# A change to a kernel

A Trainium2 kernel in raw Bass. Each change is traced through the code before it is run; then its result is given, and at the end why.

## The inputs

From the reference program:

~~~python
kernel_name = 'mk_audio_tower_d1_tok_audfeat1024_r4_31e672'
~~~

The reference program's inputs, by name, type and shape:

~~~text
x: float32 [32, 375, 80]
L0_tok_W1: float32 [640, 256]
L0_tok_b1: float32 [256]
L0_tok_W2: float32 [256, 256]
L0_tok_b2: float32 [256]
L0_tok_gamma: float32 [256]
L0_tok_beta: float32 [256]
L0_attn_kernel: float32 [3, 16, 256, 64]
L0_attn_WO: float32 [1, 1024, 256]
L0_ffn_shared_up: float32 [1, 256, 1024]
L0_ffn_shared_down: float32 [1, 1024, 256]
L0_ffn_routed_up: float32 [8, 256, 1024]
L0_ffn_routed_down: float32 [8, 1024, 256]
L0_ffn_router_w: float32 [256, 8]
~~~

## The kernel

This version passes the check below. Parts that the changes do not touch are left out, as marked.

~~~python
from contextlib import ExitStack
import concourse.bass as bass
from concourse import mybir
ALU = mybir.AluOpType
ACT = mybir.ActivationFunctionType
F32 = mybir.dt.float32
F32R = mybir.dt.float32r
I32 = mybir.dt.int32
U32 = mybir.dt.uint32
AX = mybir.AxisListType.X
P = 128
EPS = 1e-5
HI, LO = 0, 1
PASSES = ((HI, HI), (HI, LO), (LO, HI))
class Chain:
    def __init__(self, eng, sem, start=0):
        self.eng, self.sem, self.start, self.n = eng, sem, start, 0
    def then(self, ins):
        self.n += 1
        ins.then_inc(self.sem, 1)
        self.eng.wait_ge(self.sem, self.start + self.n)
def ge(eng, s, value):
    if not (isinstance(value, int) and value <= 0):
        eng.wait_ge(s, value)
# ... lines 25 to 39 left out
def audio_tower_kernel(nc, x, W1, b1, W2, b2, gamma, beta, qkv_w, WO, sh_up, sh_down, rt_up, rt_down, router_w, out):
    B, L, D = x.shape
    STRIDE, FRAMES = 4, 8
    KF = STRIDE * D
    SL = 1 + (L + STRIDE - (L - FRAMES) % STRIDE - FRAMES) // STRIDE
    FG = SL + 1
    TP = SL
    HD = W2.shape[1]
    MC = HD // P
    GB = 4
    NG = B // GB
    N = GB * TP
    R = 124
    C = N // R
    NC = NG * C
    PITCH = C * P
    assert C * R == N and W2.shape[1] == 2 * P
    _, H, _, DH = qkv_w.shape
    NJ = H // 2
    SCALE = 1.0 / (DH * DH * H)
# ... lines 60 to 70 stand in the diff
        def ps(c, name, shape, dt=F32):
            return c.enter_context(nc.psum_tensor(name, shape, dt))
        def sem(c, name):
            return c.enter_context(nc.semaphore(name))
# ... lines 75 to 77 left out
        ident = sb(ctx, "ident", [P, P])
        zero_c = sb(ctx, "zero_c", [P, 1])
        unit_c = sb(ctx, "unit_c", [P, 1])
        half3_c = sb(ctx, "half3_c", [P, 1])
        root_consts = lambda n: (unit_c[0:n, 0:1], half3_c[0:n, 0:1])
# ... lines 83 to 90 stand in the diff
            return h_s[0:R, bass.ds(g, 1), :, :].rearrange("p o m n -> p (o m n)")[:, lo:hi]
        def h_chunk(g, c):
            return h_rows(g, c * HD, (c + 1) * HD)
        with ExitStack() as c:
# ... lines 95 to 97 left out
            raw_s = sb(c, "raw_s", [P, 7, HD])
            raw_w = sb(c, "raw_w", [P, 4096])
            w1 = sb(c, "w1", [P, 2, 5, HD], F32R)
# ... lines 101 to 112 left out
            tr_ps = ps(c, "tr_ps", [P, 2, 4, P])
# ... lines 114 to 193 left out
            def _(pool):
# ... lines 195 to 197 left out
                pool.memset(ident[:, :], 0.0).then_inc(ident_zero, 1)
# ... lines 199 to 256 left out
            def _(act):
# ... lines 258 to 281 left out
                for i, part in enumerate(W_PARTS):
                    act.wait_ge(w_in[i], 32 if i == 1 else 16)
                    for q in part:
                        to = w1[:, HI, q, :] if q < 5 else w2[:, HI, q - 5, :]
                        act.activation(to, raw_s[:, q, :], ACT.Copy).then_inc(w_hi, 1)
# ... lines 287 to 303 left out
            def _(dve):
                def turned_lo(g, b):
                    dve.wait_ge(grp_hi, g * GB + (b + 1))
                    dve.tensor_tensor(grp[g % 2][:, LO, :, b, 0:FG], tr_ps[:, b % 2, 0:3, 0:FG],
                                      grp[g % 2][:, HI, :, b, 0:FG], ALU.subtract).then_inc(grp_lo, 1)
                def split1(g, m):
                    ge(dve, l2_done, g * MC)
                    dve.wait_ge(l1_relu, g * MC + (m + 1))
                    dve.tensor_copy(t1s[:, HI, m, :], t1[:, m, :]).then_inc(l1_hi, 1)
# ... lines 313 to 326 left out
                for q in range(7):
                    dve.wait_ge(w_hi, q + 1)
                    to, hi_part = ((w1[:, i, q, :] if q < 5 else w2[:, i, q - 5, :]) for i in (LO, HI))
                    dve.tensor_tensor(to, raw_s[:, q, :], hi_part, ALU.subtract).then_inc(w_lo, 1)
# ... lines 331 to 381 left out
        rank = sb(ctx, "rank", small)
# ... lines 383 to 387 left out
        next_row = sb(ctx, "next_row", [R, E])
        numbers = sb(ctx, "numbers", [R, E])
# ... lines 390 to 395 left out
        filled = [sem(ctx, "filled_act"), sem(ctx, "filled_dve")]
        taken = [sem(ctx, "taken_act"), sem(ctx, "taken_dve")]
# ... lines 398 to 403 stand in the diff
        kept = sem(ctx, "kept")
        turned_there = sem(ctx, "turned_there")
# ... lines 406 to 413 left out
        cleared = sem(ctx, "cleared")
# ... lines 415 to 423 left out
        with ExitStack() as c:
            NU = 2 * NJ
            VW = 2 * P
# ... lines 427 to 436 left out
            zeros = sb(c, "zeros", [P, 2 * HD], F32R)
# ... lines 438 to 458 left out
            def tiles(kind):
# ... lines 460 to 469 left out
            SERIES = {"start": ["p10", "p11", "z10", "z11", "q0", "k0"], "drain": ["z20", "z21", "logits", "rank"]}
            SERIES.update({kind: tiles(kind) for kind in ("first", "middle", "last")})
            def number(g, tile, back=0):
                bank = bank_of(tile)
                series = {kind: [t for t in ts if bank_of(t) == bank] for kind, ts in SERIES.items()}
                size = {kind: len(ts) for kind, ts in series.items()}
                before = size["start"] + size["first"]
                if not isinstance(g, int):
                    return (g - 1) * size["middle"] + (before + series["middle"].index(tile) + 1 - back * size["middle"])
                g -= back
                if g < 0:
                    return series["start"].index(tile) + 1
                if g == 0:
                    return size["start"] + series["first"].index(tile) + 1
                if g < NG - 1:
                    return before + (g - 1) * size["middle"] + series["middle"].index(tile) + 1
                before += (NG - 2) * size["middle"]
                if g == NG - 1:
                    return before + series["last"].index(tile) + 1
                return before + size["last"] + series["drain"].index(tile) + 1
# ... lines 490 to 492 left out
            def rows_tile(pe, g, r, n):
# ... lines 494 to 496 left out
                for c in range(lo, hi):
                    for m in range(MC):
                        at = (c - lo) * HD + m * P
# ... lines 500 to 507 left out
            def logits_tile(pe, g, n):
                pe.wait_ge(taken[0], number(g, "z20"))
# ... lines 510 to 547 left out
            def moments(dve, g, i, n):
                ge(dve, ln[i]["chain"], n * LN_STEPS)
                for c in range(C):
# ... lines 551 to 553 left out
                    if i == 0 and c in (0, 2):
                        dve.wait_ge(taken[0], number(g, "p1%d" % (c // 2)))
# ... lines 556 to 558 left out
            def spread(dve, i, n):
# ... lines 560 to 567 left out
                dve.tensor_scalar(row_t[i][:, :], row_mv[i][:, :, 1], EPS, None, ALU.add).then_inc(ln[i]["chain"], 1)
                dve.wait_ge(ln[i]["chain"], n * LN_STEPS + 3)
                seed(dve, row_r[i][:, :], row_t[i][:, :]).then_inc(ln[i]["chain"], 1)
            def root(eng, i, n, steps=range(1, ROOT_STEPS)):
                for step in steps:
                    eng.wait_ge(ln[i]["chain"], n * LN_STEPS + 3 + step)
                    newton(eng, step, row_r[i][:, :], row_h[i][:, :], row_t[i][:, :], root_consts(R)).then_inc(ln[i]["chain"], 1)
            def normalise(dve, g, i, n, to):
                dve.wait_ge(ln[i]["chain"], n * LN_STEPS + LN_STEPS)
                if to is x_rows and not (isinstance(n, int) and n == 0):
                    dve.wait_ge(scattered, n * (2 * C * 16))
                    dve.wait_ge(filled[1], number(g, "z21", back=1))
# ... lines 580 to 584 left out
            def lo(dve, g, i, m, n):
                dve.wait_ge(ln[i]["hi"], n * MC + (m + 1))
                to, z = (xg, split2)[i], pj_ps[:, m, 0:N]
                dve.tensor_tensor(to[:, LO, m, :], z, to[:, HI, m, :], ALU.subtract).then_inc(taken[m], 1)
            def handed(dve, g):
                for m in range(MC):
                    dve.wait_ge(taken[m], number(g, "z2%d" % m))
                dve.sem_inc(split_done, 1)
            def keep(dve, n, x):
                dve.wait_ge(ln[1]["out"], n + 1)
                dve.tensor_tensor(h_rows(n), h_rows(n), x[:, :, :].rearrange("p c n -> p (c n)"), ALU.add).then_inc(kept, 1)
# ... lines 596 to 598 left out
            wide = lambda a: a.unsqueeze(2).broadcast_to(small)
            def route(dve, n, step, at=None):
# ... lines 601 to 629 left out
                elif step == "masks":
                    every = numbers[:, :].unsqueeze(1).broadcast_to(small)
# ... lines 632 to 634 left out
                elif step == "both":
                    dve.tensor_tensor(both[:, 0:C, :], mask[:, 0, :, :], mask[:, 1, :, :], ALU.add).then_inc(masks_done, 1)
# ... lines 637 to 643 left out
                elif step == "slots":
                    dve.tensor_reduce(slot_f[:, :, :], pick[:, :, :, :], AX, ALU.add).then_inc(slots_known, 1)
# ... lines 646 to 649 left out
            def take_ranks(dve, g, n):
                dve.wait_ge(filled[1], number(g, "rank"))
                route(dve, n, "rank", pj_ps[0:R, 1, 0:(C + 1) * E])
                dve.wait_ge(r_chain, n * R_STEPS + 10)
                dve.tensor_tensor(next_row[:, :], next_row[:, :], pj_ps[0:R, 1, C * E:(C + 1) * E], ALU.add
                                  ).then_inc(taken[1], 1)
            def take_logits(dve, g, n):
                dve.wait_ge(filled[1], number(g, "logits"))
                route(dve, n, "copy", pj_ps[0:R, 1, 0:C * 2 * E].rearrange("p (c s e) -> p c e s", c=C, s=2))
                dve.wait_ge(r_chain, n * R_STEPS + 1)
                dve.sem_inc(taken[1], 1)
            def scatter(pool, n, i, x):
# ... lines 662 to 668 stand in the diff
                    out=slots, out_offset=bass.IndirectOffsetOnAxis(ap=slot_now[:, k, c:c + 1], axis=0),
                    in_=x[:, c, :], in_offset=None).then_inc(scattered, 16)
            def load_split(sp, g):
                sp.dma_start(sx[:, :, :, :].rearrange("p s m n -> p s (m n)").bitcast(F32),
                             ln_out[bass.ds(g, 1)].rearrange("o p s n -> p (o s) n")).then_inc(sx_in, 16)
            def store_split(sp, n):
                sp.wait_ge(split_done, n + 1)
                sp.dma_start(ln_out[bass.ds(n, 1)].rearrange("o p s n -> p (o s) n"),
                             split2[:, :, :, :].rearrange("p s m n -> p s (m n)").bitcast(F32)).then_inc(stored, 16)
            def run(eng, start, group, drain):
# ... lines 679 to 686 left out
            def _(sp):
# ... lines 688 to 691 left out
                sp.dma_start(raw2[:, 2048:4096].rearrange("p (c n) -> p c n", c=FC),
                             sh_down[0].rearrange("(c p) n -> p c n", p=P)).then_inc(raw2_in, 16)
# ... lines 694 to 702 stand in the diff
            def _(pe):
                def v_tile(g, tile):
# ... lines 705 to 707 left out
                    for m in range(MC):
                        for dp, wp in PASSES:
                            at = m * 1024 + jj * VW
                            ins = pe.matmul(pj_ps[0:TP, b % 2, 0:VW], xg[:, dp, m, b * TP:(b + 1) * TP],
# ... lines 712 to 714 left out
                def qk_tile(g, tile):
# ... lines 716 to 718 left out
                    for m in range(MC):
                        for wp, dp in PASSES:
                            at = m * 2048 + t * 1024 + j * P
# ... lines 722 to 725 left out
                def scores(g, j):
                    for t in range(2):
                        pe.wait_ge(taken[t], number(g, "qk"[t] + str(j), back=0 if j else 1))
# ... lines 729 to 742 left out
                def values(g, j):
                    if j % 2 == 0:
                        for b in range(2, 4):
                            pe.wait_ge(taken[b % 2], number(g, "v%d%d" % (j // 2, b)))
                    pe.wait_ge(turned_out, g * NU + 2 * (j + 1))
                    ge(pe, o_lo, g * NJ + j)
                    for b in range(GB):
                        cols = slice(b * TP, (b + 1) * TP)
                        for h in range(2):
                            at = (j % 2) * P + h * DH
# ... lines 753 to 755 left out
                def output(g, j, cs=range(C)):
# ... lines 757 to 759 left out
                    for c in cs:
                        for k, (wp, dp) in enumerate(PASSES):
                            at = 2048 + j * HD
# ... lines 763 to 767 left out
                def group(g, behind, ahead):
                    V = {0: "00 01", 1: "02 03", 3: "10 11", 5: "12 13", 7: "20 21", 9: "22 23", 11: "30 31", 12: "32 33"}
                    for s in range(NU):
# ... lines 771 to 791 left out
                        if s == NU - 1 and ahead:
                            pe.wait_ge(taken[1], number(g, "z11"))
# ... lines 794 to 924 left out
            def _(dve):
# ... lines 926 to 936 left out
                def add(n):
                    dve.wait_ge(wo_done, n * NJ + NJ)
                    for i, (lo, hi) in enumerate(HALVES):
                        at = h_rows(n, lo * HD, hi * HD)
# ... lines 941 to 1046 left out
            def _(pool):
# ... lines 1048 to 1061 left out
                def start():
                    pool.memset(zeros[:, :].bitcast(F32), 0.0).then_inc(ring_zero, 1)
# ... lines 1064 to 1067 left out
                    pool.affine_select(out=before_w[:, :], in_=tri, compare_op=ALU.is_gt, fill=0.0, base=0,
                                       pattern=[[1, R]], channel_multiplier=-1).then_inc(tri_set, 1)
                    pool.wait_ge(rw_in, 16)
                    pool.tensor_tensor(rw_s[:, :, HI, :], rw[:, :, :], zero_c[:, 0:1].unsqueeze(2).broadcast_to([P, MC, E]),
# ... lines 1072 to 1077 stand in the diff
                with pool.Fori(2, NG - 1) as g:
                    group(g, True, True)
                group(NG - 1, True, False)
        raw_sh.close()
        with ExitStack() as c:
# ... lines 1083 to 1099 stand in the diff
            gelu_done = sem(c, "gelu_done")
            act_hi = sem(c, "act_hi")
            act_lo = sem(c, "act_lo")
            dn_done = sem(c, "dn_done")
            summed = sem(c, "summed")
# ... lines 1105 to 1110 left out
            rows_loaded = sem(c, "rows_loaded")
            xt_done = sem(c, "rxt_done")
# ... lines 1113 to 1124 stand in the diff
            out_done = sem(c, "out_done")
            block = c.enter_context(nc.Block())
            weights = (wB, wA)
            LN, LG = NG - 1, NG
# ... lines 1129 to 1146 stand in the diff
                for i in range(2 * C):
                    scatter(pool, LN, i, z_rows)
                def fetch(n, par, up, down):
                    w = weights[par]
                    pool.dma_start(raw[:, 0:2048].rearrange("p (c n) -> p c n", c=MC), up).then_inc(w_in, 16)
                    pool.dma_start(raw[:, 2048:4096].rearrange("p (c n) -> p c n", c=FC), down).then_inc(w_in, 16)
                    pool.wait_ge(w_in, n * 32)
                    if isinstance(n, int) and n == 1:
                        pool.wait_ge(dn_done, G1 * C)
                    else:
                        pool.wait_ge(rdn_done, 1 + tiles_before(pool, n - 1))
# ... lines 1158 to 1165 left out
                def fetch_expert(e, par):
                    fetch(e, par, rt_up[bass.ds(e, 1)].rearrange("o (c p) n -> p (o c) n", p=P),
                          rt_down[bass.ds(e, 1)].rearrange("o (c p) n -> p (o c) n", p=P))
# ... lines 1169 to 1171 left out
                pool.wait_ge(tiles_set, 1)
                with pool.Fori(1, E // 2) as i:
# ... lines 1174 to 1190 stand in the diff
                SPLIT = ((0, 112), (112, R))
                out_rows = out.rearrange("b s n -> (b s) n")
                def store_out(g, chunks=range(C)):
                    sp.wait_ge(combined, (g + 1) * C)
                    sp.wait_ge(summed, g * C + chunks[-1] + 1)
                    to = out_rows[g * N:(g + 1) * N, :].rearrange("(c p) n -> p c n", p=R)[:, chunks[0]:chunks[-1] + 1, :]
                    at = h_rows(g, chunks[0] * HD, (chunks[-1] + 1) * HD).rearrange("p (c n) -> p c n", n=HD)
                    for lo, hi in SPLIT:
                        sp.dma_start(to[lo:hi], at[lo:hi]).then_inc(out_done, 16)
                sp.dma_start(raw[:, 0:2048].rearrange("p (c n) -> p c n", c=MC),
                             rt_up[0].rearrange("(c p) n -> p c n", p=P)).then_inc(w0_in, 16)
                sp.dma_start(raw[:, 2048:4096].rearrange("p (c n) -> p c n", c=FC),
                             rt_down[0].rearrange("(c p) n -> p c n", p=P)).then_inc(w0_in, 16)
                sp.wait_ge(up_done, FC)
                load_split(sp, 1)
                store_split(sp, LN)
                for g in range(2, G1 + 1):
                    sp.wait_ge(up_done, g * FC)
                    load_split(sp, g)
# ... lines 1210 to 1225 stand in the diff
                    store_out(LN, range(c, c + 1))
                sp.wait_ge(out_done, (LN + C) * 32)
            @block.tensor
            def _(pe):
                def up(w, g, fs=range(FC)):
                    if fs[0] == 0:
                        pe.wait_ge(sx_in, (g + 1) * 16)
                    for f in fs:
                        if f >= 4 or not (isinstance(g, int) and g == 0):
                            pe.wait_ge(act_lo, g * FC + (f - 3))
                        k = 0
                        for m in range(MC):
                            for wp, dp in PASSES:
                                at = m * F + f * P
# ... lines 1240 to 1243 left out
                def down(w, g, cs=range(C)):
                    for c in cs:
                        if c == 2:
                            pe.wait_ge(summed, g * C + 1)
# ... lines 1248 to 1250 left out
                        for f in range(FC):
                            if c == 0:
                                pe.wait_ge(act_lo, g * FC + (f + 1))
                            for dp, wp in PASSES:
                                at = 2048 + f * HD
                                ins = pe.matmul(dn_chunk(c), act_s[:, dp, f, c * R:(c + 1) * R], w[:, wp, at:at + HD],
                                                start=(k == 0), stop=(k == 3 * FC - 1))
                                k += 1
                        ins.then_inc(dn_done, 1)
# ... lines 1260 to 1293 stand in the diff
                up(wA, 0, range(0, 5))
                back_tile(pe, LG, 1, 0, LN, z_rows)
                back_tile(pe, LG, 1, 1, LN, z_rows)
                up(wA, 0, range(5, 7))
                logits_tile(pe, LG, LN)
                up(wA, 0, range(7, FC))
                down(wA, 0, range(0, 1))
                rank_tile(pe, LG, LN)
                down(wA, 0, range(1, C))
                up(wA, 1)
                down(wA, 1)
# ... lines 1305 to 1310 stand in the diff
                pe.wait_ge(tiles_set, 1)
# ... lines 1312 to 1324 stand in the diff
                    up(wB, g)
                    down(wB, g)
            @block.scalar
            def _(act):
                def gelus(g, fs=range(FC)):
                    for f in fs:
# ... lines 1331 to 1342 stand in the diff
                gelus(0, range(0, 5))
                hi(act, LG, 1, 0, LN)
                hi(act, LG, 1, 1, LN)
                gelus(0, range(5, 7))
                exp_logits(act, LN)
                gelus(0, range(7, FC))
# ... lines 1349 to 1354 left out
                gelus(2, range(4, FC))
                w0_part(3)
# ... lines 1357 to 1381 stand in the diff
                    gelus(g)
                    load_split(act, g + 1)
                gelus(NG - 1)
            @block.vector
# ... lines 1386 to 1392 stand in the diff
                    if g == LN:
                        dve.wait_ge(combined, NC)
                    dve.tensor_tensor(h_chunk(g, c), h_chunk(g, c), dn_chunk(c), ALU.add).then_inc(summed, 1)
                def combine(b):
                    acc = h_chunk(b // C, b % C)
                    dve.wait_ge(gathered[b % YR], b // YR * 32 + 32)
                    dve.wait_ge(*((summed, b + 1) if b < LN * C else (kept, NG)))
                    for k, done in ((0, first), (1, combined)):
                        dve.scalar_tensor_tensor(out=acc, in0=y_ring(b, k), scalar=p_q[:, k, b:b + 1], in1=acc,
                                                 op0=ALU.mult, op1=ALU.add).then_inc(done, 1)
                        if k == 0:
# ... lines 1404 to 1411 stand in the diff
                    dve.tensor_tensor(wB[:, LO, cols], raw[:, cols], wB[:, HI, cols], ALU.subtract).then_inc(w0_lo, 1)
                def splits(g, fs=range(FC)):
                    for f in fs:
# ... lines 1415 to 1435 stand in the diff
                normalise(dve, LG, 1, LN, z_rows)
                splits(0, range(0, 4))
                lo(dve, LG, 1, 0, LN)
                lo(dve, LG, 1, 1, LN)
                splits(0, range(4, 5))
                handed(dve, LG)
                take_logits(dve, LG, LN)
# ... lines 1443 to 1459 left out
                for c in range(C):
                    add(1, c)
# ... lines 1462 to 1465 left out
                splits(2, range(4, FC))
                w0_part(3)
                add(2, 0)
# ... lines 1469 to 1486 stand in the diff
                        split(g, f)
                        for b in chunks[g][f - 2:f - 1] if f >= 2 else ():
                            combine(b)
                    for c in range(C):
                        add(g, c)
# ... lines 1492 to 1509 left out
~~~

## The check

Each version is built for the chip and then run in the instruction-level simulator with its race detector on. The run must end, and the outputs must be finite and agree with the reference within bounds. A version can fail by a data race, a semaphore race, a deadlock, NaN or inf, wrong values, a read of memory that it has not written, or a refusal by the build. The simulator fills memory that was never written with NaN and refuses most reads of bytes that still belong to an earlier tile.

## Change 1, to the kernel above

~~~diff
--- before.py
+++ after.py
@@ -60,11 +60,14 @@
     F = sh_up.shape[2]
     FC = F // P
     E = rt_up.shape[0]
-    ET = 256
-    MAXT = -(-B * SL // ET)
-    CAP = MAXT * ET
+    WIDE, NARROW = 3 * P, 2 * P
+    MAXK = -(-B * SL // P)
+    CAP = MAXK * P
+    MAXB, MAXA = MAXK // 3, 3
+    TT = 2 * B * SL // NARROW + 2 * E
     ln_out = nc.dram_tensor("ln_out", (NG, P, 2, MC * N), F32).ap()
-    slots = nc.dram_tensor("slots", (E * CAP, HD), F32).ap()
+    slots = nc.dram_tensor("slots", (E * CAP + P, HD), F32).ap()
+    y_rows = nc.dram_tensor("y_rows", ((TT + MAXB + MAXA + 1) * WIDE, HD), F32).ap()
     with ExitStack() as ctx:
         def sb(c, name, shape, dt=F32):
             return c.enter_context(nc.sbuf_tensor(name, shape, dt))
@@ -83,8 +86,10 @@
         bn_scale = sb(ctx, "bn_scale", [P, MC])
         bn_shift = sb(ctx, "bn_shift", [P, MC])
         p_q = sb(ctx, "p_q", [R, 2, NC])
-        slot_q = sb(ctx, "slot_q", [R, 2, NC], U32)
-        tiles_i = sb(ctx, "tiles_i", [1, 2, E], I32)
+        slot_q = sb(ctx, "slot_q", [R, 2, NC])
+        tiles_i = sb(ctx, "tiles_i", [1, 3, E], I32)
+        limits = sb(ctx, "limits", [R, MAXK - 1])
+        turn_at = sb(ctx, "turn_at", [R, 2, MAXK - 1])
         def hidden(g, m):
             return h_s[:, bass.ds(g, 1), m, 0:N].rearrange("p o n -> p (o n)")
         def h_rows(g, lo=0, hi=C * HD):
@@ -398,6 +403,8 @@
         h_added = sem(ctx, "h_added")
         affine = sem(ctx, "affine")
         moments_there = sem(ctx, "moments_there")
+        tables_clear = sem(ctx, "tables_clear")
+        tables_set = sem(ctx, "tables_set")
         rows_free = sem(ctx, "rows_free")
         sums_there = sem(ctx, "sums_there")
         rows_there = sem(ctx, "rows_there")
@@ -662,7 +669,7 @@
                 if i == 0:
                     pool.wait_ge(slots_set, n + 1)
                     pool.wait_ge(ln[1]["out"], n + 1)
-                    pool.wait_ge(cleared, E * 16)
+                    pool.wait_ge(cleared, (E + 1) * 16)
                     pool.sem_inc(sending, 1)
                 c, k = divmod(i, 2)
                 pool.indirect_dma_start(
@@ -694,9 +701,10 @@
                 for e in range(E):
                     sp.dma_start(slots[e * CAP:(e + 1) * CAP, :].rearrange("(a p) n -> p a n", p=P),
                                  zeros[:, 0:HD].bitcast(F32).unsqueeze(1).broadcast_to([P, CAP // P, HD])).then_inc(cleared, 16)
+                sp.dma_start(slots[E * CAP:E * CAP + P, :], zeros[:, 0:HD].bitcast(F32)).then_inc(cleared, 16)
                 with sp.Fori(0, NG - 1) as g:
                     store_split(sp, g)
-                sp.wait_ge(cleared, E * 16)
+                sp.wait_ge(cleared, (E + 1) * 16)
                 sp.wait_ge(stored, (NG - 1) * 16)
                 load_split(sp, 0)
             @block.tensor
@@ -1072,6 +1080,17 @@
                                        ALU.add).then_inc(rw_hi, 1)
                     pool.wait_ge(rw_hi, 1)
                     pool.tensor_tensor(rw_s[:, :, LO, :], rw[:, :, :], rw_s[:, :, HI, :], ALU.subtract).then_inc(rw_lo, 1)
+                    for k in range(1, MAXK):
+                        pool.memset(limits[:, k - 1:k], float(k * P))
+                    a, b = turn_at[:, 0, :], turn_at[:, 1, :]
+                    pool.memset(turn_at[:, :, 0:6], 0.0)
+                    pool.memset(a[:, 6:], 1.0)
+                    pool.memset(b[:, 6:], -1.0).then_inc(tables_clear, 1)
+                    pool.wait_ge(tables_clear, 1)
+                    pool.memset(a[:, 7::3], -1.0)
+                    pool.memset(b[:, 7::3], 2.0)
+                    pool.memset(b[:, 4:5], 1.0)
+                    pool.memset(b[:, 5:6], 0.0).then_inc(tables_set, 1)
                 start()
                 group(0, False, True, False)
                 group(1, True, True, False)
@@ -1083,17 +1102,21 @@
             G1 = 3
             YR = 8
             raw = sb(c, "raw", [P, 4096])
-            limits = sb(c, "limits", [1, MAXT - 1])
-            over = sb(c, "over", [1, E, MAXT - 1])
-            tiles_f = sb(c, "tiles_f", [1, 2, E])
-            rows_in = sb(c, "rows_in", [P, 2, HD])
-            rx = sb(c, "rx", [P, 2, MC, ET], F32R)
-            act_s = sb(c, "act_s", [P, 2, FC, N], F32R)
-            rows_out = sb(c, "rows_out", [P, 2, HD])
+            found = sb(c, "found", [R, E])
+            over = sb(c, "over", [R, 3, E, MAXK - 1])
+            tiles_f = sb(c, "tiles_f", [R, 3, E])
+            edges = sb(c, "edges", [R, 3, E])
+            jumps = sb(c, "jumps", [R, 3, E])
+            beyond = sb(c, "beyond", [R, 2 * NC, 3 * E])
+            moved = sb(c, "moved", [R, 2 * NC])
+            y_at = sb(c, "y_at", [R, 2, NC], U32)
+            rows_in = sb(c, "rows_in", [P, 3, HD])
+            rx = sb(c, "rx", [P, 2, MC, WIDE], F32R)
+            act_s = sb(c, "act_s", [P, 2, FC, WIDE], F32R)
+            rows_out = sb(c, "rows_out", [P, 3, HD])
             up_ps = ps(c, "up_ps", [P, 4, 512])
             dn_ps = ps(c, "dn_ps", [P, MC, 512])
             tr_ps = pj_ps
-            act_ps = (dn_ps[:, 1, 0:ET], tr_ps[:, 1, 0:ET])
             tiles_set = sem(c, "tiles_set")
             v_chain = sem(c, "t_chain")
             up_done = sem(c, "up_done")
@@ -1113,12 +1136,16 @@
             x_hi = sem(c, "rx_hi")
             x_lo = sem(c, "rx_lo")
             rup_done = sem(c, "rup_done")
+            ract_hi = sem(c, "ract_hi")
             rgelu_done = sem(c, "rgelu_done")
             ract_lo = sem(c, "ract_lo")
             rdn_done = sem(c, "rdn_done")
             y_out = sem(c, "y_out")
             y_stored = sem(c, "y_stored")
             rows_ready = sem(c, "rows_ready")
+            m_chain = sem(c, "m_chain")
+            dn_clear = sem(c, "dn_clear")
+            y_at_set = sem(c, "y_at_set")
             gathered = [sem(c, "gathered_%d" % b) for b in range(YR)]
             first = sem(c, "first")
             combined = sem(c, "combined")
@@ -1129,18 +1156,20 @@
             def dn_chunk(k):
                 return dn_ps[0:R, k % 2, k // 2 * HD:(k // 2 + 1) * HD]
             def tiles_before(eng, e):
-                return eng.value_load(tiles_i[0:1, 1, bass.ds(e, 1)], min_val=0, max_val=2 * B * SL // ET + E)
+                return eng.value_load(tiles_i[0:1, 2, bass.ds(e, 1)], min_val=0, max_val=TT)
             def tiles_of(eng, e):
-                return eng.value_load(tiles_i[0:1, 0, bass.ds(e, 1)], min_val=1, max_val=MAXT), tiles_before(eng, e)
-            def first_row(e, t):
-                return nc.s_assert_within(e * CAP + t * ET, 0, E * CAP - ET,
+                wide = eng.value_load(tiles_i[0:1, 0, bass.ds(e, 1)], min_val=1, max_val=MAXB)
+                narrow = eng.value_load(tiles_i[0:1, 1, bass.ds(e, 1)], min_val=1, max_val=MAXA)
+                return wide, narrow, tiles_before(eng, e)
+            def first_row(row):
+                return nc.s_assert_within(row, 0, E * CAP + P - WIDE,
                                           skip_runtime_bounds_check_because="an expert's tiles are among its slots")
             def y_ring(b, k):
                 at = (2 * (b % YR) + k) * HD
                 return raw[0:R, at:at + HD]
             @block.gpsimd
             def _(pool):
-                for s in (rgelu_done, y_out, ract_lo, y_stored, rdn_done, xt_done):
+                for s in (rgelu_done, ract_lo, y_stored, rdn_done, xt_done):
                     pool.sem_inc(s, 1)
                 for i in range(2 * C):
                     scatter(pool, LN - 1, i, x_rows)
@@ -1174,17 +1203,18 @@
                     for par in range(2):
                         fetch_expert(i * 2 + par, par)
                 fetch(E, 0, sh_up[0].rearrange("(c p) n -> p c n", p=P), sh_down[0].rearrange("(c p) n -> p c n", p=P))
-                n, t0 = tiles_of(pool, E - 1)
-                pool.wait_ge(y_stored, 1 + (t0 + n) * 16)
+                wide, narrow, t0 = tiles_of(pool, E - 1)
+                pool.wait_ge(y_stored, 17 + (t0 + wide + narrow) * 16)
                 pool.sem_inc(rows_ready, 1)
                 pool.wait_ge(rows_ready, 1)
+                pool.wait_ge(y_at_set, 1)
                 for b in range(NC):
                     if b >= YR:
                         pool.wait_ge(combined, b - YR + 1)
                     for k in range(2):
                         pool.indirect_dma_start(
-                            out=y_ring(b, k), out_offset=None, in_=slots,
-                            in_offset=bass.IndirectOffsetOnAxis(ap=slot_q[:, k, b:b + 1], axis=0)
+                            out=y_ring(b, k), out_offset=None, in_=y_rows,
+                            in_offset=bass.IndirectOffsetOnAxis(ap=y_at[:, k, b:b + 1], axis=0)
                             ).then_inc(gathered[b % YR], 16)
             @block.sync
             def _(sp):
@@ -1210,16 +1240,18 @@
                 sp.wait_ge(stored, NG * 16)
                 sp.wait_ge(tiles_set, 1)
                 sp.wait_ge(scattered, 2 * NC * 16)
+                def load_rows(n0, row):
+                    sp.wait_ge(xt_done, 1 + n0)
+                    sp.dma_start(rows_in[:, :, :], slots[bass.ds(row, WIDE), :].rearrange("(a p) n -> p a n", p=P)
+                                 ).then_inc(rows_loaded, 16)
                 with sp.Fori(0, E) as e:
-                    n, t0 = tiles_of(sp, e)
-                    with sp.Fori(0, n) as t:
-                        sp.wait_ge(xt_done, 1 + t0 + t)
-                        sp.dma_start(rows_in[:, :, :], slots[bass.ds(first_row(e, t), ET), :].rearrange("(p a) n -> p a n", a=2)
-                                     ).then_inc(rows_loaded, 16)
-                n, t0 = tiles_of(sp, E - 1)
-                sp.wait_ge(xt_done, 1 + t0 + n)
-                sp.wait_ge(y_stored, 1 + 16)
-                sp.dma_start(rows_in[:, :, :], slots[0:ET, :].rearrange("(p a) n -> p a n", a=2)).then_inc(rows_loaded, 16)
+                    wide, narrow, t0 = tiles_of(sp, e)
+                    with sp.Fori(0, wide) as t:
+                        load_rows(t0 + t, first_row(e * CAP + t * WIDE))
+                    with sp.Fori(0, narrow) as t:
+                        load_rows(t0 + wide + t, first_row(e * CAP + wide * WIDE + t * NARROW))
+                wide, narrow, t0 = tiles_of(sp, E - 1)
+                load_rows(t0 + wide + narrow, 0)
                 for g in range(LN):
                     store_out(g)
                 for c in range(C):
@@ -1260,34 +1292,33 @@
                 def turn_rows(n0):
                     pe.wait_ge(rows_loaded, n0 * 16 + 16)
                     for m in range(MC):
-                        for a in range(2):
-                            ins = pe.transpose(tr_ps[:, 0, (2 * m + a) * P:(2 * m + a + 1) * P],
-                                               rows_in[:, a, m * P:(m + 1) * P], ident[:, :])
+                        for a in range(3):
+                            ins = pe.transpose(tr_ps[:, m, a * P:(a + 1) * P], rows_in[:, a, m * P:(m + 1) * P], ident[:, :])
                     ins.then_inc(xt_done, 1)
-                def tile(w, e, n0):
+                def tile(w, e, n0, width):
                     pe.wait_ge(w_split, e + 1)
                     pe.wait_ge(x_lo, n0 + 1)
                     for f in range(FC):
-                        pe.wait_ge(rgelu_done, 1 + n0 * FC + max(f - 3, 0))
+                        pe.wait_ge(ract_lo, 1 + n0 * FC + max(f - 3, 0))
                         k = 0
                         for m in range(MC):
                             for wp, dp in PASSES:
                                 at = m * F + f * P
-                                ins = pe.matmul(up_ps[:, f % 4, 0:ET], w[:, wp, at:at + P], rx[:, dp, m, :],
+                                ins = pe.matmul(up_ps[:, f % 4, 0:width], w[:, wp, at:at + P], rx[:, dp, m, 0:width],
                                                 start=(k == 0), stop=(k == 5))
                                 k += 1
                         ins.then_inc(rup_done, 1)
                     turn_rows(n0 + 1)
                     pe.wait_ge(y_out, 1 + n0)
                     pe.wait_ge(summed, G1 * C)
-                    for a in range(2):
+                    for a in range(width // P):
                         k = 0
                         for f in range(FC):
                             if a == 0:
                                 pe.wait_ge(ract_lo, 1 + n0 * FC + (f + 1))
                             for dp, wp in PASSES:
                                 at = 2048 + f * HD
-                                ins = pe.matmul(dn_ps[:, 0, a * HD:(a + 1) * HD], act_s[:, dp, f, a * P:(a + 1) * P],
+                                ins = pe.matmul(dn_ps[:, a // 2, a % 2 * HD:(a % 2 + 1) * HD], act_s[:, dp, f, a * P:(a + 1) * P],
                                                 w[:, wp, at:at + HD], start=(k == 0), stop=(k == 3 * FC - 1))
                                 k += 1
                     ins.then_inc(rdn_done, 1)
@@ -1305,6 +1336,7 @@
                 up(wA, 2)
                 down(wA, 2, range(0, 2))
                 pe.wait_ge(taken[0], number(LG, "z20"))
+                pe.wait_ge(taken[1], number(LG, "rank"))
                 turn_rows(0)
                 down(wA, 2, range(2, C))
                 pe.wait_ge(x_lo, 1)
@@ -1312,13 +1344,15 @@
                 with pe.Fori(0, E // 2) as i:
                     for par in range(2):
                         e = i * 2 + par
-                        n, t0 = tiles_of(pe, e)
-                        with pe.Fori(0, n) as t:
-                            tile(weights[par], e, t0 + t)
+                        wide, narrow, t0 = tiles_of(pe, e)
+                        with pe.Fori(0, wide) as t:
+                            tile(weights[par], e, t0 + t, WIDE)
+                        with pe.Fori(0, narrow) as t:
+                            tile(weights[par], e, t0 + wide + t, NARROW)
                 pe.wait_ge(w_split, E + 1)
-                n, t0 = tiles_of(pe, E - 1)
-                pe.wait_ge(x_lo, t0 + n + 1)
-                pe.wait_ge(y_out, 1 + t0 + n)
+                wide, narrow, t0 = tiles_of(pe, E - 1)
+                pe.wait_ge(x_lo, t0 + wide + narrow + 1)
+                pe.wait_ge(y_out, 1 + t0 + wide + narrow)
                 up(wB, G1)
                 down(wB, G1)
                 with pe.Fori(G1 + 1, NG) as g:
@@ -1331,12 +1365,12 @@
                         act.wait_ge(up_done, g * FC + (f + 1))
                         if f == 0 and not (isinstance(g, int) and g == 0):
                             act.wait_ge(dn_done, g * C)
-                        act.activation(act_s[:, HI, f, :], up_ps[:, f % 4, 0:N], ACT.Gelu).then_inc(act_hi, 1)
+                        act.activation(act_s[:, HI, f, 0:N], up_ps[:, f % 4, 0:N], ACT.Gelu).then_inc(act_hi, 1)
                         act.wait_ge(act_hi, g * FC + (f + 1))
                         act.activation(up_ps[:, f % 4, 0:N], up_ps[:, f % 4, 0:N], ACT.Gelu).then_inc(gelu_done, 1)
                 def take_x(n0):
                     act.wait_ge(xt_done, 1 + n0 + 1)
-                    act.activation(rx[:, HI, :, :].rearrange("p m t -> p (m t)"), tr_ps[:, 0, :], ACT.Copy).then_inc(x_hi, 1)
+                    act.activation(rx[:, HI, :, :], tr_ps[:, :, 0:WIDE], ACT.Copy).then_inc(x_hi, 1)
                 def w0_part(q):
                     cols = slice(q * 1024, (q + 1) * 1024)
                     act.activation(wB[:, HI, cols], raw[:, cols], ACT.Copy).then_inc(w0_hi, 1)
@@ -1357,25 +1391,29 @@
                 take_x(0)
                 act.wait_ge(summed, G1 * C)
                 act.wait_ge(tiles_set, 1)
+                def store_y(n0):
+                    act.wait_ge(y_out, 1 + n0)
+                    act.dma_start(y_rows[bass.ds(n0 * WIDE, WIDE), :].rearrange("(a p) n -> p a n", p=P), rows_out[:, :, :]
+                                  ).then_inc(y_stored, 16)
+                def tile(n0, width):
+                    for f in range(FC):
+                        act.wait_ge(rup_done, n0 * FC + (f + 1))
+                        if f == 0:
+                            act.wait_ge(rdn_done, 1 + n0)
+                        act.activation(act_s[:, HI, f, 0:width], up_ps[:, f % 4, 0:width], ACT.Gelu).then_inc(ract_hi, 1)
+                        act.wait_ge(ract_hi, n0 * FC + (f + 1))
+                        act.activation(up_ps[:, f % 4, 0:width], up_ps[:, f % 4, 0:width], ACT.Gelu).then_inc(rgelu_done, 1)
+                        if f == 4:
+                            store_y(n0)
+                    take_x(n0 + 1)
                 with act.Fori(0, E) as e:
-                    n, t0 = tiles_of(act, e)
-                    with act.Fori(0, n) as t:
-                        n0 = t0 + t
-                        for f in range(FC):
-                            act.wait_ge(rup_done, n0 * FC + (f + 1))
-                            act.wait_ge(ract_lo, 1 + n0 * FC + max(f - 1, 0))
-                            act.activation(act_ps[f % 2], up_ps[:, f % 4, 0:ET], ACT.Gelu)
-                            if f == 0:
-                                act.wait_ge(rdn_done, 1 + n0)
-                            act.activation(act_s[:, HI, f, 0:ET], up_ps[:, f % 4, 0:ET], ACT.Gelu).then_inc(rgelu_done, 1)
-                        take_x(n0 + 1)
-                        act.wait_ge(rdn_done, 1 + n0 + 1)
-                        act.wait_ge(y_stored, 1 + n0 * 16)
-                        act.activation(rows_out[:, :, :].rearrange("p a n -> p (a n)"), dn_ps[:, 0, :], ACT.Copy
-                                       ).then_inc(y_out, 1)
-                        act.wait_ge(y_out, 1 + n0 + 1)
-                        act.dma_start(slots[bass.ds(first_row(e, t), ET), :].rearrange("(p a) n -> p a n", a=2),
-                                      rows_out[:, :, :]).then_inc(y_stored, 16)
+                    wide, narrow, t0 = tiles_of(act, e)
+                    with act.Fori(0, wide) as t:
+                        tile(t0 + t, WIDE)
+                    with act.Fori(0, narrow) as t:
+                        tile(t0 + wide + t, NARROW)
+                wide, narrow, t0 = tiles_of(act, E - 1)
+                store_y(t0 + wide + narrow)
                 gelus(G1)
                 load_split(act, G1 + 1)
                 with act.Fori(G1 + 1, NG - 1) as g:
@@ -1386,7 +1424,7 @@
             def _(dve):
                 def split(g, f):
                     dve.wait_ge(gelu_done, g * FC + (f + 1))
-                    dve.tensor_tensor(act_s[:, LO, f, :], up_ps[:, f % 4, 0:N], act_s[:, HI, f, :], ALU.subtract
+                    dve.tensor_tensor(act_s[:, LO, f, 0:N], up_ps[:, f % 4, 0:N], act_s[:, HI, f, 0:N], ALU.subtract
                                       ).then_inc(act_lo, 1)
                 def add(g, c):
                     dve.wait_ge(dn_done, g * C + (c + 1))
@@ -1404,8 +1442,7 @@
                             dve.wait_ge(first, b + 1)
                 def take_x(n0):
                     dve.wait_ge(x_hi, n0 + 1)
-                    dve.tensor_tensor(rx[:, LO, :, :].rearrange("p m t -> p (m t)"), tr_ps[:, 0, :],
-                                      rx[:, HI, :, :].rearrange("p m t -> p (m t)"), ALU.subtract).then_inc(x_lo, 1)
+                    dve.tensor_tensor(rx[:, LO, :, :], tr_ps[:, :, 0:WIDE], rx[:, HI, :, :], ALU.subtract).then_inc(x_lo, 1)
                 def w0_part(q):
                     cols = slice(q * 1024, (q + 1) * 1024)
                     dve.wait_ge(w0_hi, q + 1)
@@ -1415,21 +1452,42 @@
                         split(g, f)
                 def count_tiles():
                     ch = Chain(dve, v_chain)
-                    for k in range(MAXT - 1):
-                        dve.memset(limits[:, k:k + 1], float(ET * (k + 1)))
-                    for e in range(E):
-                        ins = dve.tensor_scalar(tiles_f[:, 0, e:e + 1], next_row[0:1, e:e + 1], float(-e * CAP), None, ALU.add)
+                    every = numbers[:, :]
+                    wide = [R, E, MAXK - 1]
+                    dve.wait_ge(tables_set, 1)
+                    ch.then(dve.tensor_scalar(edges[:, 0, :], every, float(CAP), None, ALU.mult))
+                    ch.then(dve.tensor_tensor(found[:, :], next_row[:, :], edges[:, 0, :], ALU.subtract))
+                    ch.then(dve.tensor_tensor(over[:, 2, :, :], found[:, :].unsqueeze(2).broadcast_to(wide),
+                                              limits[:, :].unsqueeze(1).broadcast_to(wide), ALU.is_gt))
+                    for i in range(2):
+                        ins = dve.tensor_tensor(over[:, i, :, :], over[:, 2, :, :],
+                                                turn_at[:, i, :].unsqueeze(1).broadcast_to(wide), ALU.mult)
                     ch.then(ins)
-                    wide = [1, E, MAXT - 1]
-                    ch.then(dve.tensor_tensor(over[:, :, :], tiles_f[:, 0, :].unsqueeze(2).broadcast_to(wide),
-                                              limits[:, :].unsqueeze(1).broadcast_to(wide), ALU.is_gt))
-                    ch.then(dve.tensor_reduce(tiles_f[:, 0, :], over[:, :, :], AX, ALU.add))
-                    ch.then(dve.tensor_scalar(tiles_f[:, 0, :], tiles_f[:, 0, :], 1.0, None, ALU.add))
-                    ch.then(dve.memset(tiles_f[:, 1, :], 0.0))
+                    ch.then(dve.tensor_reduce(tiles_f[:, 0:2, :], over[:, 0:2, :, :], AX, ALU.add))
+                    ch.then(dve.tensor_scalar(tiles_f[:, 0:2, :], tiles_f[:, 0:2, :], 1.0, None, ALU.add))
+                    ch.then(dve.tensor_tensor(found[:, :], tiles_f[:, 0, :], tiles_f[:, 1, :], ALU.add))
+                    ch.then(dve.memset(tiles_f[:, 2, :], 0.0))
                     for e in range(1, E):
-                        ch.then(dve.tensor_tensor(tiles_f[:, 1, e:e + 1], tiles_f[:, 1, e - 1:e], tiles_f[:, 0, e - 1:e],
-                                                  ALU.add))
-                    dve.tensor_copy(tiles_i[:, :, :], tiles_f[:, :, :]).then_inc(tiles_set, 1)
+                        ch.then(dve.tensor_tensor(tiles_f[:, 2, e:e + 1], tiles_f[:, 2, e - 1:e], found[:, e - 1:e], ALU.add))
+                    dve.tensor_copy(tiles_i[:, :, :], tiles_f[0:1, :, :]).then_inc(tiles_set, 1)
+                def find_places():
+                    ch = Chain(dve, m_chain)
+                    at = slot_q[:, :, :].rearrange("p k c -> p (k c)")
+                    all_edges, all_jumps = (t[:, :, :].rearrange("p i e -> p (i e)") for t in (edges, jumps))
+                    wide = [R, 2 * NC, 3 * E]
+                    for i in (1, 2):
+                        ins = dve.tensor_scalar(edges[:, i, :], tiles_f[:, 0, :], float(WIDE), float(i * NARROW), ALU.mult, ALU.add)
+                    dve.tensor_scalar(jumps[:, 0, 1:E], found[:, 0:E - 1], float(WIDE), float(-CAP - 2 * P), ALU.mult, ALU.add)
+                    dve.memset(jumps[:, 0, 0:1], float(WIDE))
+                    ch.then(dve.memset(jumps[:, 1:3, :], float(P)))
+                    ch.then(dve.tensor_scalar(edges[:, 1:3, :], edges[:, 1:3, :], float(CAP), None, ALU.min))
+                    ch.then(dve.tensor_tensor(edges[:, 1:3, :], edges[:, 1:3, :],
+                                              edges[:, 0:1, :].broadcast_to([R, 2, E]), ALU.add))
+                    ch.then(dve.tensor_tensor(beyond[:, :, :], at.unsqueeze(2).broadcast_to(wide),
+                                              all_edges.unsqueeze(1).broadcast_to(wide), ALU.is_ge))
+                    ch.then(dve.tensor_tensor(beyond[:, :, :], beyond[:, :, :], all_jumps.unsqueeze(1).broadcast_to(wide), ALU.mult))
+                    ch.then(dve.tensor_reduce(moved[:, :], beyond[:, :, :], AX, ALU.add))
+                    dve.tensor_tensor(y_at[:, :, :].rearrange("p k c -> p (k c)"), moved[:, :], at, ALU.add).then_inc(y_at_set, 1)
                 moments(dve, LG, 1, LN)
                 spread(dve, 1, LN)
                 root(dve, 1, LN)
@@ -1469,18 +1527,31 @@
                 take_x(0)
                 add(2, 1)
                 add(2, 2)
+                def put_y(n0):
+                    dve.wait_ge(rdn_done, 1 + n0)
+                    dve.wait_ge(y_stored, 1 + n0 * 16)
+                    dve.tensor_copy(rows_out[:, :, :].rearrange("p a n -> p (a n)"),
+                                    dn_ps[:, :, :].rearrange("p b n -> p (b n)")[:, 0:3 * HD]).then_inc(y_out, 1)
+                def tile(n0, width):
+                    for f in range(FC):
+                        dve.wait_ge(rgelu_done, 1 + n0 * FC + (f + 1))
+                        dve.tensor_tensor(act_s[:, LO, f, 0:width], up_ps[:, f % 4, 0:width], act_s[:, HI, f, 0:width],
+                                          ALU.subtract).then_inc(ract_lo, 1)
+                        if f == 1:
+                            put_y(n0)
+                    take_x(n0 + 1)
+                dve.memset(dn_ps[96:P, :, :].rearrange("p b n -> p (b n)")[:, 0:3 * HD], 0.0).then_inc(dn_clear, 1)
+                dve.wait_ge(dn_clear, 1)
                 dve.wait_ge(tiles_set, 1)
                 with dve.Fori(0, E) as e:
-                    n, t0 = tiles_of(dve, e)
-                    with dve.Fori(0, n) as t:
-                        n0 = t0 + t
-                        for f in range(FC):
-                            dve.wait_ge(rgelu_done, 1 + n0 * FC + (f + 1))
-                            dve.tensor_tensor(act_s[:, LO, f, 0:ET], act_ps[f % 2], act_s[:, HI, f, 0:ET],
-                                              ALU.subtract).then_inc(ract_lo, 1)
-                        take_x(n0 + 1)
-                n, t0 = tiles_of(dve, E - 1)
-                dve.wait_ge(rdn_done, 1 + t0 + n)
+                    wide, narrow, t0 = tiles_of(dve, e)
+                    with dve.Fori(0, wide) as t:
+                        tile(t0 + t, WIDE)
+                    with dve.Fori(0, narrow) as t:
+                        tile(t0 + wide + t, NARROW)
+                find_places()
+                wide, narrow, t0 = tiles_of(dve, E - 1)
+                put_y(t0 + wide + narrow)
                 chunks = {G1: range(0, 3), G1 + 1: range(3, 8), G1 + 2: range(8, 13), G1 + 3: range(13, 18), G1 + 4: range(18, NC)}
                 for g in range(G1, NG):
                     for f in range(FC):
~~~

### Trace

1. Hunks in order.
 - Constants: `WIDE`=384, `NARROW`=256, `CAP` from `MAXK`, `slots` grown by P rows, new DRAM `y_rows`.
 - `slot_q` becomes F32, `tiles_i` has 3 rows, `limits` moves to the outer scope and `turn_at` is added there. New semaphores `tables_clear`, `tables_set`.
 - `cleared` reaches (E+1)*16 through one more DMA. Pool fills the tables.
 - Last-phase buffers are widened; `found`, `edges`, `jumps`, `beyond`, `moved`, `y_at` added; `act_ps` removed; semaphores `ract_hi`, `m_chain`, `dn_clear`, `y_at_set` added.
 - `tiles_of` returns three values. Pool's initial increment of `y_out` goes. The gather reads `y_rows` through `y_at`.
 - SP: `load_rows`. PE: three transposes into both `tr_ps` banks, `ract_lo` waits, width argument, extra `taken[1]` wait.
 - ACT: in-place Gelu, `store_y`. DVE: `put_y`, `count_tiles`, `find_places`, memset of `dn_ps[96:P]`.

2. Sizes. `chunks` ends at G1+4=7 with `range(18, NC)`, and C=3 fits `dn_chunk`; so NG=8, B=32, NC=24, N=372, TP=93 and B*SL=2976. `MAXK`=24, `CAP`=3072, `MAXB`=8. `raw[:, 0:2048]` as MC rows gives F=1024, FC=8.

3. Do the tables give a cover? Indices 0..22. After the second pass, a = 0 for 0..5, 1 at 6, -1 at 7, 10, ..., 22, and 1 otherwise. b = 0,0,0,0,1,0, then -1, 2, -1, -1, 2, and so on.
 - K=1..5: (wide, narrow)=(1,1), covers 5. K=6, 7: (1,2), covers 7. K=8: (2,1), 8. K=9: (1,3), 9. K=10: (2,2). K=11: (3,1). K=12: (2,3).
 - K=23: (7,1), 23 blocks. K=24: (6,3), 24 blocks.
 - So wide is 1..7 and narrow 1..3, inside the `value_load` limits. An expert's tile count is at most count/256+2, so its prefix stays within `TT`.
 - Overlapping memsets are split by `tables_clear`; the others are disjoint. DVE waits `tables_set`, whose increment is on Pool's last memset. Each Q7 core takes its instructions in turn and completion needs all eight, so the earlier memsets are done.

4. Are row reads in bounds and written? The last narrow tile starts at most (24-2)*128=2816 rows into an expert and reads 384, reaching CAP+128. For e=E-1 that is E*CAP+P, exactly the new size. The extra P rows are zeroed by the added DMA, and both printed `cleared` waits rise to (E+1)*16. SP waits `scattered` too. Nobody writes `slots` after that, so the dropped `y_stored` wait in SP guards nothing. `y_rows` needs tile `TT+8+3` at most, and it has TT+12 tiles. Closed.

5. Does `find_places` match the stores? `put_y(n0)` copies the result of tile n0-1, and `store_y(n0)` puts it at n0*384, so tile j lies at (j+1)*384. `jumps[0,0]`=384 gives the 1. For later experts each jump is 384*tiles - CAP - 256, and the two passed inner edges give back 2*128. Their sum is 384*(1+T_e) - e*CAP.
 - Inside an expert, offset 384w+256 is the second narrow tile: its y offset is 384(w+1), so +128. At 384w+512 another +128.
 - Edges clipped to CAP fall on the next expert's start and are then passed exactly once. For w=7, 2688+512=3200 becomes 3072. Correct.
 - `found` has been overwritten with wide+narrow by then, as `jumps` needs. All values are far below 2^24.
 - `numbers` must hold 0..E-1 on all R rows. Its fill is left out; its use as the broadcast operand of "masks" over R rows fits that.

6. DVE hazards in those chains. Each dependent op follows `ch.then`. In `find_places` the unsignalled ones (two `edges` scalars, two `jumps` writes) precede the signalled memset on a strict FIFO engine. The `slot_q` writer is left out; the dtype change turns a converting copy into an F32 result, and `y_at` is U32 for the indirect DMA. Pool waits `y_at_set` before its first gather.

7. First trip, n0=0. Pool gives `rgelu_done`, `ract_lo`, `y_stored`, `rdn_done`, `xt_done` one each.
 - PE f=0..3 waits `ract_lo`≥1; f=4 waits ≥2, so DVE has read bank 0; f=7 waits ≥5.
 - ACT waits `rup_done`≥1, `rdn_done`≥1, writes HI with `ract_hi`=1, waits for it, then writes the bank in place, `rgelu_done`=2. DVE waits 2 and makes LO.
 - After f=1 DVE does `put_y(0)`: `rdn_done`≥1, `y_stored`≥1, `y_out`=1. ACT at f=4 waits `y_out`≥1 and stores, `y_stored`=17. PE's down waits `y_out`≥1.
 
8. Can `rgelu_done`≥2 be met by two ACT increments, now that PE does not wait on that semaphore? PE's first up needs `ract_lo`≥1, which only Pool can give at that point, and Pool increments `rgelu_done` before `ract_lo` in its list. So the offset is already in. The other offset semaphores are each waited at ≥1 before their real increments can occur.

9. Does `put_y(0)` read unwritten PSUM? It reads 768 columns on 128 partitions. `down(wA, 2)` wrote chunks 0, 1, 2 at bank 0 low, bank 1 low, bank 0 high, on rows 0..123. The memset zeroes rows 96..127 over the same 768 columns, waited on by `dn_clear`, and follows `add(2, 2)` on DVE. PE writes `dn_ps` only after `y_out`≥1. A narrow tile leaves bank 1 stale but finite, and no `y_at` points to it.

10. Middle trip n0=5: `put_y(5)` waits `rdn_done`≥6 (five downs plus one) and `y_stored`≥81, five stores. ACT's HI at f=0 waits `rdn_done`≥6, so PE's reads of `act_s` are over. PE down waits `y_out`≥6, given after DVE's f=1, which needs only ups f=0,1. No cycle.

11. Last trip, total T. DVE runs `find_places`, then `put_y(T)`: `rdn_done`≥1+T holds. ACT's `store_y(T)` brings `y_stored` to 1+16(T+1)=17+16T, Pool's wait exactly. PE waits `y_out`≥1+T before `up(wB, G1)` and `down`, so `dn_ps` is free. ACT's `gelus(G1)` comes after `store_y(T)`, which orders it behind the last down.

12. Transposes in bank 1 of `pj_ps`. Formerly only bank 0 held them. `turn_rows(0)` now also waits `taken[1]` for "rank", last of the drain series, incremented by `take_ranks` after its PSUM read. Later `turn_rows(n0+1)` follows `x_lo`≥n0+1, after both ACT and DVE have read `tr_ps`. The Trainium skill's PSUM page makes two engines in one bank and quadrant an error; ACT reads, signals `x_hi`, then DVE reads, so they never overlap. `rx` is rewritten only after `xt_done`, which trails the ups in PE's order.

13. Legality. Matmul width 384 fits a 512-column bank; PSUM writes from ACT and DVE are fp32; none of the new Pool operands is in PSUM. Semaphores grow by six. SBUF growth in the last phase is roughly 12 KiB for E=8 (`beyond` 4608 B, `rx` 2048, `over` 1856, row buffers 2048, `act_s` 768), and under 400 B in earlier phases. The full total cannot be formed from the printed lines. The big last-phase pieces, two weight buffers, `raw`, `h_s` and `act_s`, leave ample room below 208 KiB.

14. Weighing. No fault was found. The riskiest new access is `put_y(0)` reading rows 124..127 of `dn_ps`, closed by `dve.memset(dn_ps[96:P, ...` and `dn_clear`. Next is the shared bank 1 of `pj_ps`, closed by the added `taken[1]` wait. Remaining doubt lies in unseen fills of `numbers` and `slot_q` and in the space total. The forecast is that the version passes.

Verdict before the run: it passes the check (chance of passing: 80 in 100).

### Result

The version failed with a data race.

~~~text
RaceCondition: Single-core race (core 0)
WRITE(dn_ps) without proper synchronization with prior op READ(dn_ps) which is DVE instruction #1234, but this WRITE is only synchronized with DVE instructions through #1231.
Prior Instruction I-9648 : DVE TensorTensor wait:S[dn_done]>=9 out=[dt.float32@h_s_set+2048:[[6144, 124], [1, 256]]] in=[dt.float32@h_s_set+2048:[[6144, 124], [1, 256]], dt.float32@dn_ps_set+256:[[1024, 124], [1, 256]]] op=AluOpType.add  update:S[summed]++1
Current Instruction I-9649 : DVE Memset out=[dt.float32@dn_ps_set+98304:[[1024, 32], [1, 768]]] mode=Const constant=0  update:S[dn_clear]++1
~~~

## Trying a fix

The message names two DVE instructions. The prior one is the add of `add(2, 2)`: it waited for `dn_done` at 2*3+3 = 9, reads `dn_ps` from column 256 on partitions 0..123 and increments `summed`. The current one is the new `dve.memset(dn_ps[96:P, ...` over columns 0..767 on partitions 96..127. They share partitions 96..123 of chunk 2. The read is DVE instruction #1234, while the memset is ordered only through #1231. No wait stands between them, and queue order on DVE does not show that the read has finished. The added memset set this off. Its own `dn_clear` orders only what comes later. One repair is to wait, before the memset, for all nine adds. `summed` reaches `G1 * C` = 9 exactly with `add(2, 2)`, so that wait also covers `add(2, 0)` and `add(2, 1)`, needs no new semaphore and keeps the clearing.

~~~diff
--- before.py
+++ after.py
@@ -1541,4 +1541,5 @@
                             put_y(n0)
                     take_x(n0 + 1)
+                dve.wait_ge(summed, G1 * C)
                 dve.memset(dn_ps[96:P, :, :].rearrange("p b n -> p (b n)")[:, 0:3 * HD], 0.0).then_inc(dn_clear, 1)
                 dve.wait_ge(dn_clear, 1)
~~~

The wait makes the completion of all nine adds precede the memset, and `dn_clear` then orders `put_y(0)`. It cannot deadlock, because the adds stand earlier in the same queue, and the tenth `summed` increment comes after the wait. The other dependent steps in `count_tiles`, `find_places` and `tile` have their waits. What remains is a fault that this stop hid, likely in the left-out fills of `numbers` or `slot_q`. A pass is the likelier outcome. Chance of passing: 82 in 100.

The patched version passed the check.

The run confirms that the race is gone, and the check found no other fault behind it; the patched version was not run on a chip. The added wait supplies the missing completion order and cures the fault. It keeps the whole change. The forecast's doubt about the fills of `numbers` and `slot_q` was, as it said, a guess at left-out lines.

## Why change 1 failed

The deciding rule comes from the message: a write by DVE must be synchronised with an earlier DVE read of the same bytes, and queue order on DVE does not count for that. Before the change DVE wrote nothing to `dn_ps` here. ACT, through `act_ps`, and PE did, each behind `wait_ge(summed, G1 * C)`.

Chip harm is unclear. The Trainium skill's VectorE page measures stale same-engine reads after writes and says its DRAIN is no visibility fence, but a write after a read is another case. The queue is strict FIFO, and the memset reaches column 256 only after 256 earlier columns, so damage looks unlikely.

The trace in hindsight. Step 9 went wrong: it closed the memset with "follows `add(2, 2)` on DVE", taking issue order for completion. It computed the 768 columns and the rows 96 to 127, and listed chunk 2 in bank 0 high, so the overlap was already on paper. The question of which wait orders the memset after the read was not asked. PE and ACT each have a wait for `summed` at `G1 * C`, while DVE had none before the memset. Step 14 then called `dn_clear` the closing line, although it protects only what follows the memset, such as `put_y(0)`.

Step 6 leaned on FIFO too, for unsignalled writes. The message names none of those writes, and in the printed code a later signalled operation is waited on before their data is used. The patched version leaves them as they were and passes. Among the figures that hold are the tile covers of step 3, the 2816-row start of step 4 and the `y_stored` count 17+16T of step 11.

To carry over. When a change adds a DVE write to bytes that an earlier DVE instruction reads, find a wait before the write that proves that the reader has completed. It may be on the reader's own semaphore or on one that can only be reached after the reader completed. A semaphore raised by the new write orders only its successors.
